# A change to a kernel

A Trainium2 kernel in Tile. Each change is traced through the code before it is run; then its result is given, and at the end why.

## The inputs

The reference program's inputs, by name, type and shape:

~~~text
x: float32 [3125, 256]
src: int32 [103125]
dst: int32 [103125]
edge_attr_16: float32 [103125, 16]
edge_attr_4: float32 [103125, 4]
L0_gnn_Wp: float32 [256, 256]
L0_gnn_a_src: float32 [1, 8, 32]
L0_gnn_a_trg: float32 [1, 8, 32]
L0_gnn_Wskip: float32 [256, 256]
L0_gnn_bias: float32 [256]
L0_mix_Wqkv: float32 [256, 768]
L0_mix_Wproj: float32 [256, 256]
L0_mix_bproj: float32 [256]
L0_mix_ln_g: float32 [256]
L0_mix_ln_b: float32 [256]
L0_mix_Wg1: float32 [256, 64]
L0_mix_bg1: float32 [64]
L0_mix_Wg2: float32 [64, 256]
L0_mix_bg2: float32 [256]
L0_ffn_gamma: float32 [256]
L0_ffn_beta: float32 [256]
L0_ffn_Wr: float32 [256, 8]
L0_ffn_br: float32 [8]
L0_ffn_W1: float32 [8, 256, 512]
L0_ffn_b1: float32 [8, 512]
L0_ffn_W2: float32 [8, 512, 256]
L0_ffn_b2: float32 [8, 256]
L1_gnn_W1: float32 [4, 64, 256]
L1_gnn_a1: float32 [4, 128]
L1_gnn_W2: float32 [256, 256]
L1_gnn_a2: float32 [512]
L1_mix_Wq: float32 [256, 256]
L1_mix_Wk: float32 [256, 256]
L1_mix_Wv: float32 [256, 256]
L1_mix_Wm: float32 [256, 256]
L1_mix_W1: float32 [512, 512]
L1_mix_W2: float32 [512, 256]
L1_mix_g1: float32 [256]
L1_mix_b1: float32 [256]
L1_mix_g2: float32 [256]
L1_mix_b2: float32 [256]
L1_ffn_sW1: float32 [256, 256]
L1_ffn_sb1: float32 [256]
L1_ffn_sW2: float32 [256, 128]
L1_ffn_sb2: float32 [128]
L1_ffn_sW3: float32 [128, 256]
L1_ffn_sb3: float32 [256]
L1_ffn_eW1: float32 [4, 256, 128]
L1_ffn_eb1: float32 [4, 128]
L1_ffn_eW2: float32 [4, 128, 64]
L1_ffn_eb2: float32 [4, 64]
L1_ffn_eW3: float32 [4, 64, 256]
L1_ffn_eb3: float32 [4, 256]
L1_ffn_gW: float32 [256, 4]
L1_ffn_gb: float32 [4]
L2_gnn_W: float32 [256, 256]
L2_gnn_att_src: float32 [4, 64]
L2_gnn_att_dst: float32 [4, 64]
L2_gnn_bias: float32 [256]
L2_gnn_gamma: float32 [256]
L2_gnn_beta: float32 [256]
L2_mix_Wq: float32 [256, 256]
L2_mix_Wkv: float32 [512, 256]
L2_mix_Wproj: float32 [256, 256]
L2_mix_bproj: float32 [256]
L2_ffn_Wr: float32 [256, 8]
L2_ffn_br: float32 [8]
L2_ffn_W1: float32 [8, 256, 256]
L2_ffn_b1: float32 [8, 256]
L2_ffn_g1: float32 [8, 256]
L2_ffn_be1: float32 [8, 256]
L2_ffn_m1: float32 [8, 256]
L2_ffn_v1: float32 [8, 256]
L2_ffn_W2: float32 [8, 256, 256]
L2_ffn_b2: float32 [8, 256]
L2_ffn_g2: float32 [8, 256]
L2_ffn_be2: float32 [8, 256]
L2_ffn_m2: float32 [8, 256]
L2_ffn_v2: float32 [8, 256]
L2_ffn_Wo: float32 [8, 256, 256]
L2_ffn_bo: float32 [8, 256]
L3_gnn_W_n: float32 [256, 256]
L3_gnn_attn_l: float32 [8, 32, 4]
L3_gnn_attn_r: float32 [8, 32, 4]
L3_gnn_attn_m: float32 [8, 16, 4]
L3_mix_kln_weight: float32 [8, 1, 32]
L3_mix_kln_bias: float32 [8, 1, 32]
L3_mix_vln_weight: float32 [8, 1, 32]
L3_mix_vln_bias: float32 [8, 1, 32]
L3_ffn_W1: float32 [256, 1024]
L3_ffn_b1: float32 [1024]
L3_ffn_Wg: float32 [1024, 8]
L3_ffn_bg: float32 [8]
L3_ffn_Wd: float32 [8, 1024, 256]
L3_ffn_bd: float32 [8, 256]
~~~

## The kernel

This version passes the check below. Parts that the changes do not touch are left out, as marked.

~~~python
from contextlib import ExitStack
import numpy as np
import concourse.bacc as bacc
import concourse.bass as bass
import concourse.tile as tile
from concourse import mybir
from concourse.bass_utils import run_bass_kernel_spmd
F32 = mybir.dt.float32
BF16 = mybir.dt.bfloat16
I32 = mybir.dt.int32
I16 = mybir.dt.int16
U8 = mybir.dt.uint8
AF = mybir.ActivationFunctionType
OP = mybir.AluOpType
# ... lines 15 to 19 left out
TP = 125
NT = N // TP
C = 256
# ... lines 23 to 31 left out
NS = -(-N // P)
GN = 5
NG = N // GN
SEG = 256
# ... lines 36 to 52 left out
class Net:
    def __init__(self, ctx, tc, ins):
# ... lines 55 to 59 left out
        self.norms = ctx.enter_context(tc.tile_pool(name="norms", bufs=7))
# ... lines 61 to 67 left out
        self.above = c.tile([P, P], F32, name="above")
        nc.vector.tensor_scalar(self.above, d, 0.0, None, op0=OP.is_gt)
# ... lines 70 to 77 left out
    def sort_edges(self):
# ... lines 79 to 81 left out
        with ExitStack() as s:
# ... lines 83 to 134 left out
            for k in range(NCH):
# ... lines 136 to 179 left out
                for j in range(CH):
                    st = nc.gpsimd.indirect_dma_start(
                        out=self.rec, out_offset=bass.IndirectOffsetOnAxis(ap=pos[:, j:j + 1], axis=0),
                        in_=rec[:, j, :], in_offset=None)
                    tc.declare_no_dep(st.ins, group="rec", reason="each edge has a place of its own")
                    tc.add_to_no_dep_group("rec", st.ins)
# ... lines 186 to 189 left out
        self.same = c.tile([P, NE], F32, name="same")
# ... lines 191 to 254 left out
        for i, (t0, nt) in enumerate(groups):
# ... lines 256 to 286 left out
    def gnn_nodes(self, name, xT, H, EC):
# ... lines 288 to 293 left out
        with ExitStack() as s:
# ... lines 295 to 299 left out
            for t in range(NT):
# ... lines 301 to 311 left out
                st = nc.gpsimd.indirect_dma_start(
                    out=self.eterm, out_offset=bass.IndirectOffsetOnAxis(ap=self.first_i[:, t:t + 1], axis=0),
                    in_=ed[:, t, :], in_offset=None)
                tc.declare_no_dep(st.ins, group="e_" + name, reason="each node has a row of its own")
                tc.add_to_no_dep_group("e_" + name, st.ins)
# ... lines 317 to 329 left out
    def gnn_edges(self, name, H, EC, slope, masked=False):
# ... lines 331 to 339 left out
        with ExitStack() as s:
# ... lines 341 to 347 left out
            for k in range(NCH):
# ... lines 349 to 384 left out
                nc.scalar.activation(f, f, AF.Exp)
                nc.vector.tensor_sub(l, l, m[:, 1:, :])
                nc.scalar.activation(l, l, AF.Exp)
# ... lines 388 to 414 left out
            nc.scalar.activation(x, x, AF.Exp)
# ... lines 416 to 429 left out
    def gnn_gather(self, att, sums, carry, H, eps=None, loop_slope=None):
# ... lines 431 to 434 left out
        with ExitStack() as s:
# ... lines 436 to 441 left out
            for t0 in range(0, NT, G):
# ... lines 443 to 450 left out
                if loop_slope is not None:
# ... lines 452 to 461 left out
                    both.append(own)
# ... lines 463 to 466 left out
                for g in both:
                    nc.vector.tensor_sub(g[:, :, HW:], g[:, :, HW:], top)
                    nc.scalar.activation(g[:, :, HW:], g[:, :, HW:], AF.Exp)
                    v = g[:, :, :HW].rearrange("p t (h d) -> p t h d", h=H)
                    nc.vector.tensor_mul(v, v, g[:, :, HW:][:, :, :, None].to_broadcast([TP, G, H, D + 1]))
                    vs.append(v)
# ... lines 473 to 480 left out
            if eps is not None:
# ... lines 482 to 492 left out
                nc.scalar.activation(seen, seen, AF.Exp)
# ... lines 494 to 542 left out
    def moments(self, src, group):
        nc = self.nc
        t0, nt = group
        mv = self.norms.tile([TP, 4, 2], F32, name="mv")
        for t in range(nt):
            st = self.norms.tile([TP, nc.vector.BN_STATS_DIM], F32, name="bn_st")
            nc.vector.bn_stats(st, src[:, t0 + t, :])
            nc.vector.bn_aggr(mv[:, t, :], st)
        return mv
    def normed(self, out, src, group, mv):
        nc = self.nc
        t0, nt = group
        rstd = self.norms.tile([TP, 4], F32, name="rstd")
        nc.scalar.activation(rstd[:, :nt], mv[:, :nt, 1], AF.Sqrt, bias=self.eps5[:TP], scale=1.0)
        nc.vector.reciprocal(rstd[:, :nt], rstd[:, :nt])
        for t in range(nt):
            nc.vector.tensor_scalar(out[:, t0 + t, :], src[:, t0 + t, :], mv[:, t, 0:1], rstd[:, t:t + 1],
                                    op0=OP.subtract, op1=OP.mult)
    def layernorm_twice(self, out, src, group):
        nc = self.nc
        w = self.norms
        t0, nt = group
        mv = w.tile([TP, 4, 2], F32, name="mv")
        for t in range(nt):
            st = w.tile([TP, nc.vector.BN_STATS_DIM], F32, name="bn_st")
            nc.vector.bn_stats(st, src[:, t0 + t, :])
            nc.vector.bn_aggr(mv[:, t, :], st)
        rstd = w.tile([TP, 4], F32, name="rstd")
        nc.scalar.activation(rstd[:, :nt], mv[:, :nt, 1], AF.Sqrt, bias=self.eps10[:TP], scale=1.0 + 1e-5)
        nc.vector.reciprocal(rstd[:, :nt], rstd[:, :nt])
        for t in range(nt):
            nc.vector.tensor_scalar(out[:, t0 + t, :], src[:, t0 + t, :], mv[:, t, 0:1], rstd[:, t:t + 1],
# ... lines 575 to 586 left out
        at = pool.tile([TP, n], F32, name="at_" + tag)
# ... lines 588 to 590 left out
    def top2(self, pool, v):
# ... lines 592 to 599 left out
        nc.scalar.activation(w2, w2, AF.Exp)
# ... lines 601 to 610 left out
    def exponents(self, pool, v):
# ... lines 612 to 617 left out
        nc.scalar.activation(p, p, AF.Exp)
# ... lines 619 to 651 left out
    def elu_plus_1(self, pool, out, p, tag):
        nc = self.nc
        shape = list(out.shape)
        e = pool.tile(shape, F32, name="elu_e" + tag)
        nc.scalar.activation(e, p, AF.Exp)
        r = pool.tile(shape, F32, name="elu_r" + tag)
        nc.scalar.activation(r, p, AF.Relu)
        nc.vector.scalar_tensor_tensor(out, e, 1.0, r, op0=OP.min, op1=OP.add)
    def mix0(self, x, xn, xT):
        nc, tc = self.nc, self.tc
        with ExitStack() as s:
# ... lines 663 to 692 left out
            with tc.tile_pool(name="m0k", bufs=1) as kp:
# ... lines 694 to 703 left out
                for m in range(KC):
                    nc.scalar.activation(kT[:, m, :], kT[:, m, :], AF.Exp, bias=mx[:, m:m + 1], scale=1.0)
# ... lines 706 to 793 left out
    def keys_values(self, c, w, x, xn, xT, wkv, work, add=lambda i: None):
# ... lines 795 to 797 left out
        with tc.tile_pool(name="la1", bufs=1, space=PSUM) as ps1, tc.tile_pool(name="la4", bufs=3, space=PSUM) as ps, \
# ... lines 799 to 806 left out
            for t in range(NT):
# ... lines 808 to 824 left out
                if t > 1 and need <= min(done, NT):
                    need = next(work, 0)
# ... lines 827 to 846 left out
    def mix1(self, x, xn, xT, work=iter(()), results=None):
        nc, tc = self.nc, self.tc
        with ExitStack() as s:
# ... lines 850 to 881 left out
                    p = ps.tile([TP, 2, C], F32, name="p_t")
# ... lines 883 to 886 left out
            def network(t0, nt):
# ... lines 888 to 891 left out
                    p = ps.tile([P, 512], F32, name="p_t")
# ... lines 893 to 898 left out
                for f in range(4):
                    p = ps.tile([P, 512], F32, name="p_q")
                    self.mm(p[:, :n], [(w1[:, k, f * P:(f + 1) * P], both[k]) for k in range(4)])
                    nc.scalar.activation(h[:, f, :n], p[:, :n], AF.Relu)
                for t in range(0, nt, 2):
                    m = min(2, nt - t)
                    p = ps.tile([TP, 2, C], F32, name="p_t")
# ... lines 906 to 914 left out
            for i in range(len(GROUPS) + 1):
                if i < len(GROUPS):
                    message(*GROUPS[i])
                next(work, None)
                if i:
                    network(*GROUPS[i - 1])
                next(work, None)
    def elu(self, w, att, t0=0, nt=NT):
# ... lines 923 to 948 left out
    def ffn1(self, x, xn, xT, weights):
        nc, tc = self.nc, self.tc
        E = 4
        with ExitStack() as s:
# ... lines 953 to 977 left out
            for i, (t0, nt) in enumerate(GROUPS):
# ... lines 979 to 982 left out
                for m in range(KC):
                    p = ps.tile([P, 512], F32, name="p_tr")
                    self.mm(p[:, :n], [(s1[:, k, m * P:(m + 1) * P], xT[:, k, cs]) for k in range(KC)])
                    nc.scalar.activation(h1[:, m, :n], p[:, :n], AF.Relu, bias=sb1[:, m:m + 1], scale=1.0)
# ... lines 987 to 989 left out
                nc.scalar.activation(h2[:, :n], p[:, :n], AF.Relu, bias=sb2[:, 0:1], scale=1.0)
                wf = turned(i)
                pairs = []
                for j in range(E // 2):
                    hs = []
                    for e in (2 * j, 2 * j + 1):
                        p = ps.tile([P, 512], F32, name="p_tr")
                        self.mm(p[:, :n], [(e1[:, e, k, :], xT[:, k, cs]) for k in range(KC)])
                        hs.append(w.tile([P, 512], F32, name="h1e"))
                        nc.scalar.activation(hs[-1][:, :n], p[:, :n], AF.Relu, bias=eb1[:, e, :], scale=1.0)
# ... lines 1000 to 1005 left out
                    nc.scalar.activation(pair[:, :n], p[:, :n], AF.Relu, bias=eb2[:, j:j + 1], scale=1.0)
                    nc.vector.tensor_mul(pair[:, :n], pair[:, :n], g[:, :n])
                    pairs.append(pair)
# ... lines 1009 to 1015 left out
    def gnn2_out(self, x, xn, att, weights, t0=0, nt=NT):
        nc = self.nc
        for b in range(t0, t0 + nt, 2):
# ... lines 1019 to 1024 left out
            mv = self.moments(a, (0, n))
            yield
            self.normed(a, a, (0, n), mv)
# ... lines 1028 to 1033 left out
    def mix2(self, x, xn, xT, work=iter(())):
        nc, tc = self.nc, self.tc
        with ExitStack() as s:
# ... lines 1037 to 1048 left out
            for i in range(len(GROUPS) + 1):
                if i < len(GROUPS):
                    msgs[i] = self.queries(w, ps, xT, wq, kv, den, finish, *GROUPS[i])
                next(work, None)
# ... lines 1053 to 1056 left out
                        p = ps.tile([TP, 2, C], F32, name="p_t")
# ... lines 1058 to 1068 left out
        g, be, m, var, b = (v[:, i] for i in range(5))
# ... lines 1070 to 1090 left out
        t0, nt = GROUPS[0]
# ... lines 1092 to 1097 left out
    def ffn2(self, x, xn, xT, weights, tail=None, between=None):
        nc, tc = self.nc, self.tc
        E = 8
        with ExitStack() as s:
# ... lines 1102 to 1105 left out
            wfs, mid, hid, mv = {}, {}, {}, {}
# ... lines 1107 to 1112 left out
            def layer(i, e, l, h):
# ... lines 1114 to 1116 left out
                for m in range(KC):
                    p = ps.tile([P, 512], F32, name="p_tr")
                    self.mm(p[:, :n], [((w1, w2)[l][:, e, k, m * P:(m + 1) * P], h[k]) for k in range(KC)])
                    nc.scalar.activation(o[:, m, :n], p[:, :n], AF.Relu, bias=b[:, e, m:m + 1], scale=g[:, e, m:m + 1])
# ... lines 1121 to 1124 left out
            def second(i, e):
                hid[i, e] = layer(i, e, 1, mid.pop((i, e)))
            def third(i, e):
                t0, nt = GROUPS[i]
                h = hid.pop((i, e))
# ... lines 1130 to 1148 left out
            def aside(i, e):
                if i + 1 < len(GROUPS):
                    t0, nt = GROUPS[i + 1]
                    if e == 0:
                        mv[i] = self.moments(x, GROUPS[i + 1])
                    if e == 1:
                        self.normed(xn, x, GROUPS[i + 1], mv[i])
# ... lines 1156 to 1165 left out
                if tail and i == 0:
                    for _ in range(3):
                        next(tail, None)
# ... lines 1169 to 1192 left out
        for t0, nt in GROUPS:
# ... lines 1194 to 1239 left out
        for t0 in range(0, NT, 2):
# ... lines 1241 to 1297 left out
class Dense(Net):
    def prepare(self, pool, xT):
# ... lines 1300 to 1302 left out
        with ExitStack() as s:
# ... lines 1304 to 1314 left out
            at = w.tile([TP, GN], F32, name="at")
# ... lines 1316 to 1368 left out
            while group:
# ... lines 1370 to 1378 left out
            ends = w.tile([TP, 2, 16], F32, name="ends")
            for i, op in enumerate((OP.max, OP.min)):
                nc.vector.tensor_reduce(ends[:, i, :], p_ends.rearrange("p t e -> p e t"), AX.X, op)
            p = ps.tile([16, 2, TP], F32, name="p_e")
            both = w.tile([16, 2], F32, name="both_ends")
            for i, op in enumerate((OP.max, OP.min)):
                nc.tensor.transpose(p[:, i, :], ends[:, i, :], self.ident[:TP, :TP])
# ... lines 1386 to 1408 left out
    def begin(self, pool, x, xn, xT):
        nc, tc = self.nc, self.tc
        self.ctx_d = self.dram.tile([P, KC * (P + 1)], F32, name="ctx_d")
        with ExitStack() as s:
# ... lines 1413 to 1419 left out
            next(checks)
# ... lines 1421 to 1435 left out
            next(checks, None)
# ... lines 1437 to 1440 left out
    def context_tile(self, w, ps, p_ctx, xT, wkv, t):
# ... lines 1442 to 1447 left out
        nc.scalar.activation(ek, p[:, :C], AF.Exp)
# ... lines 1449 to 1490 left out
    def counts(self, pieces, later):
# ... lines 1492 to 1494 left out
        B = 10
        with ExitStack() as s:
# ... lines 1497 to 1504 left out
            for i in range(2):
                seg.append(w.tile([P, P, 2 * B], BF16, name="oh_lo").rearrange("p a b -> p (a b)").bitcast(F32)[:TP].rearrange("p (g s) -> p g s", s=SEG))
                self.part_dma(nc.scalar if i else nc.sync, seg[i], self.seg_d[i])
            for i, name in enumerate(("lo_t", "key_t")):
# ... lines 1509 to 1516 left out
                by_edge.append(t)
# ... lines 1518 to 1528 left out
            for step, g0 in enumerate(order):
# ... lines 1530 to 1562 left out
                while done < (step + 1) * PIECES0 // steps:
                    next(work, None)
# ... lines 1565 to 1625 left out
    def node_pieces(self, nodes, name, xT, H, slope, w, ps, logs=None):
# ... lines 1627 to 1631 left out
        es = w.tile([P, NS, H], F32, name="es")
        nc.gpsimd.memset(es[:, NS - 1, :], 0.0)
        nc.gpsimd.memset(zs[:, NS - 1, :], 0.0)
        nc.gpsimd.memset(zs[:, :, HW:], 0.0)
        yield GROUPS[0][1]
        at = 0
        for t0, nt in GROUPS:
            cs = slice(t0 * TP, (t0 + nt) * TP)
            p = ps.tile([P, 512], F32, name="p_a")[:H, :nt * TP]
            self.mm(p, [(gw[:, k, C + H:], xT[:, k, cs]) for k in range(KC)])
            q = w.tile([64, 512], F32, name="hg")[:H, :nt * TP]
            nc.scalar.activation(q, p, AF.Exp, scale=1.0 - slope)
            nc.sync.dma_start(q_d[:, cs], q)
            if logs:
                e = w.tile([P, KC, 512], F32, name="gate")[:H, 0, :nt * TP]
                nc.scalar.activation(e, p, AF.Copy)
                nc.sync.dma_start(logs[1][:, cs], e)
            yield t0 + nt
            while at < NS and min((at + 1) * P, N) <= (t0 + nt) * TP:
                t, at = at, at + 1
                n = min(P, N - t * P)
                p = ps.tile([P, 512], F32, name="p_a")[:, :C + H]
                self.mm(p[:n], [(xT[:, k, t * P:t * P + n], gw[:, k, :C + H]) for k in range(KC)])
                zh = zs[:n, t, :HW].rearrange("p (h d) -> p h d", h=H)
                nc.scalar.activation(zh[:, :, :D], p[:n, :C].rearrange("p (h d) -> p h d", h=H), AF.Copy)
                nc.vector.tensor_copy(es[:n, t, :], p[:n, C:])
                yield t0 + nt + (4 if at < NS and min((at + 1) * P, N) > (t0 + nt) * TP else 0)
        nc.scalar.activation(bar, es, AF.Exp, scale=slope - 1.0)
        if logs:
            nc.gpsimd.tensor_copy(logs[0][:, 0], es)
            nc.gpsimd.tensor_scalar(logs[0][:, 1], es, slope - 1.0, None, op0=OP.mult)
        nc.scalar.activation(es, es, AF.Exp)
        nc.vector.tensor_scalar(es, es, 2.0 ** -30, None, op0=OP.mult)
        yield
        for h in range(H):
            zh = zs[:, :, h * (D + 1):(h + 1) * (D + 1)]
            nc.vector.tensor_mul(zh[:, :, :D], zh[:, :, :D], es[:, :, h:h + 1].to_broadcast([P, NS, D]))
            nc.vector.tensor_copy(zh[:, :, D], es[:, :, h])
            if h % 2:
                yield
    def dense_nodes(self, c, name, xT, H, slope):
        nodes = self.nodes(c, name, H)
        with self.tc.tile_pool(name="dn", bufs=1) as w, self.tc.tile_pool(name="dnp", bufs=4, space=PSUM) as ps:
            for _ in self.node_pieces(nodes, name, xT, H, slope, w, ps):
                pass
        return nodes
    def beside(self, c, name, xT, H, slope, mix):
        nodes = self.nodes(c, name, H)
        with self.tc.tile_pool(name="dn", bufs=1) as w, self.tc.tile_pool(name="dnp", bufs=1, space=PSUM) as ps:
            work = self.node_pieces(nodes, name, xT, H, slope, w, ps)
            mix(work)
            for _ in work:
                pass
        return nodes
    def weigh(self, w, q, bar, a, n, K, width=875):
        pt = w.tile([P, width], F32, name="pt")
        self.nc.vector.scalar_tensor_tensor(pt[:K, :n], q, bar, a[:K, :n], op0=OP.max, op1=OP.mult)
        return pt
    def count_tile(self, w, t, d0, n, loops, width=875):
        nc = self.nc
        K = min(P, N - t * P)
        a = w.tile([P, width], U8, name="a")
        nc.sync.dma_start(a[:K, :n], self.count_d[t, :K, d0:d0 + n])
        if loops:
            lo, hi = max(t * P, d0), min(t * P + K, d0 + n)
            if lo < hi:
                nc.vector.tensor_add(a[:K, lo - d0:hi - d0], a[:K, lo - d0:hi - d0], self.ident[:K, lo - t * P:hi - t * P])
        return a, K
    def dense_pairs(self, att, nodes, then):
        nc, tc = self.nc, self.tc
        H, D = 8, 32
        W = D + 1
        zs, bar, q_d, log_s, log_d = nodes
        ENGINES = {mybir.EngineType.PE, mybir.EngineType.DVE, mybir.EngineType.Activation, mybir.EngineType.Pool, mybir.EngineType.SP}
        with ExitStack() as s:
            wq = s.enter_context(tc.tile_pool(name="daq", bufs=3))
            wa = s.enter_context(tc.tile_pool(name="daa", bufs=4))
            wp = s.enter_context(tc.tile_pool(name="dap", bufs=4))
            wo = s.enter_context(tc.tile_pool(name="dao", bufs=2))
            we = s.enter_context(tc.tile_pool(name="dae", bufs=2))
            ps_n = s.enter_context(tc.tile_pool(name="dapn", bufs=3, space=PSUM))
            ps_f = s.enter_context(tc.tile_pool(name="dapf", bufs=2, space=PSUM))
            ps_t = s.enter_context(tc.tile_pool(name="dapt", bufs=1, space=PSUM))
            ps = s.enter_context(tc.tile_pool(name="dapp", bufs=2, space=PSUM))
            todo = []
            def piece():
                while todo:
                    try:
                        return next(todo[0])
                    except StopIteration:
                        todo.pop(0)
            def split(nt):
                k = 3 if nt == 9 else 4
                return [(a, k) for a in range(0, nt, k)]
            def products(accs, ps, name, t0, nt, h0, t, K, pts):
                for b, (a, k) in enumerate(split(nt)):
                    if t == 0:
                        accs.append(ps.tile([P, 512], F32, name=name))
                    for i in range(2):
                        z = (h0 + i) * W
                        nc.tensor.matmul(accs[b][64 * i:64 * i + 64, :k * TP], zs[:K, t, z:z + 64], pts[i][:K, a * TP:(a + k) * TP],
                                         start=(t == 0), stop=(t == NS - 1))
            def finish(accs, t0, nt, h0):
                os = []
                for acc, (a, k) in zip(accs, split(nt)):
# ... lines 1737 to 1742 stand in the diff
                            nc.tensor.transpose(p[:, j, :], o[:, j * TP:(j + 1) * TP], self.ident)
                        yield
                        v = p[:, :k].rearrange("p t (j d) -> p t j d", d=64)
                        inv = wo.tile([TP, 4, 2], F32, name="inv")[:, :k]
                        nc.vector.tensor_scalar(inv, v[:, :, :, D], 1e-30, None, op0=OP.max)
                        nc.vector.reciprocal(inv, inv)
# ... lines 1749 to 1755 stand in the diff
                (t0, nt), h0 = near[u]
                qs[u, i] = wq.tile([P, 9 * TP], F32, name="q_head")[:, :nt * TP]
                nc.sync.dma_start(qs[u, i], dview(q_d, (h0 + i) * N + t0 * TP, [[0, P], [1, nt * TP]]))
            def near_counts(n):
                (t0, nt), _ = near[n // NS]
                counts[n] = self.count_tile(wa, n % NS, t0 * TP, nt * TP, False, 9 * TP)
            def near_weigh(n):
                u, t = divmod(n, NS)
                (_, nt), h0 = near[u]
                a, K = counts.pop(n)
                pts[n] = [self.weigh(wp, qs[u, i][:K], bar[:K, t, h0 + i:h0 + i + 1], a, nt * TP, K, width=9 * TP) for i in range(2)]
            def near_sums(n):
                u, t = divmod(n, NS)
                (t0, nt), h0 = near[u]
                if t == 0:
                    accs[u] = []
                products(accs[u], ps_n, "p_n", t0, nt, h0, t, min(P, N - t * P), pts.pop(n))
                if t == NS - 1:
                    finish(accs.pop(u), t0, nt, h0)
            f0, nf = FAR0
            nq = nf * TP
            def far_rows(u, i):
                logs[u, i] = wq.tile([P, nq], F32, name="q_log")
                nc.sync.dma_start(logs[u, i], dview(log_d, (2 * u + i) * N + f0 * TP, [[0, P], [1, nq]]))
            def far_counts(m):
                t = m % NS
                K = min(P, N - t * P)
                fars[m] = wa.tile([P, nq], BF16, name="a_far", bufs=3)
                nc.sync.dma_start(fars[m][:K], self.far_d[t, :K, :])
            def far_weigh(m):
                u, t = divmod(m, NS)
                K = min(P, N - t * P)
                a = fars.pop(m)
                out = []
                for i in range(2):
                    h = slice(2 * u + i, 2 * u + i + 1)
                    f = wp.tile([P, nq], F32, name="pt_far")
                    nc.scalar.activation(f[:K], logs[u, i][:K], AF.Relu, bias=log_s[:K, 0, t, h])
                    nc.scalar.activation(f[:K], f[:K], AF.Exp, bias=log_s[:K, 1, t, h], scale=1.0 - 0.2)
                    nc.gpsimd.tensor_tensor(f[:K], f[:K], a[:K], OP.mult)
                    out.append(f)
                far_pts[m] = out
            def far_sums(m):
                u, t = divmod(m, NS)
                if t == 0:
                    far_accs[u] = []
                products(far_accs[u], ps_f, "p_f", f0, nf, 2 * u, t, min(P, N - t * P), far_pts.pop(m))
                if t == NS - 1:
                    finish(far_accs.pop(u), f0, nf, 2 * u)
            near = [(c, h0) for c in NEAR0 for h0 in range(0, H, 2)]
            NN, NF = len(near) * NS, H // 2 * NS
            qs, counts, pts, accs, logs, fars, far_pts, far_accs = ({} for _ in range(8))
            with tc.manual_schedule(engines=ENGINES):
                near_rows(0, 0)
                near_counts(0)
                near_rows(0, 1)
                for i in range(2):
                    far_rows(0, i)
                for m in range(2):
                    far_counts(m)
                for n in range(1, 3):
                    near_counts(n)
                m = 0
                for n in range(NN + 1):
                    if n < NN:
                        u, t = divmod(n, NS)
                        near_weigh(n)
                        if n + 3 < NN:
                            near_counts(n + 3)
                        if t in (12, NS - 1) and u + 1 < len(near):
                            near_rows(u + 1, int(t > 12))
                    if m <= NF and 9 * n >= 16 * m:
                        if m < NF:
                            far_weigh(m)
                            if m + 2 < NF:
                                far_counts(m + 2)
                            v, k = divmod(m, NS)
                            if v + 1 < H // 2:
                                if k == 12:
                                    far_rows(v + 1, 0)
                                if k == NS - 1:
                                    far_rows(v + 1, 1)
                        if m:
                            far_sums(m - 1)
                        m += 1
                    if n:
                        near_sums(n - 1)
                    piece()
                while todo:
                    piece()
    def dense(self, att, nodes, then, loops=False, early=None):
        nc, tc = self.nc, self.tc
        H, D = 4, 64
        W = D + 1
        zs, bar, q_d = nodes
        with ExitStack() as s:
            wq = s.enter_context(tc.tile_pool(name="daq", bufs=6))
            wa = s.enter_context(tc.tile_pool(name="daa", bufs=4))
            wp = s.enter_context(tc.tile_pool(name="dap", bufs=7))
            wo = s.enter_context(tc.tile_pool(name="dao", bufs=1))
            ps1 = s.enter_context(tc.tile_pool(name="dap1", bufs=1, space=PSUM))
            ps = s.enter_context(tc.tile_pool(name="dapp", bufs=2, space=PSUM))
            work = iter(())
            for t0, nt in ((0, 6), (6, 6), (12, 6), (18, 7)):
                d0, n = t0 * TP, nt * TP
                half = (nt + 1) // 2
                banks = [(0, half * TP), (half * TP, n)]
                qs = []
                for i in range(4):
                    qs.append(wq.tile([P, 875], F32, name="q_head"))
                    nc.scalar.dma_start(qs[i][:, :n], dview(q_d, i * N + d0, [[0, P], [1, n]]))
                acc = [ps1.tile([P, 2, 512], F32, name=f"acc{i}") for i in range(3)]
                with tc.manual_schedule(engines={mybir.EngineType.PE}):
                    for t in range(NS):
                        a, K = self.count_tile(wa, t, d0, n, loops)
                        pts = [self.weigh(wp, qs[i][:K, :n], bar[:K, t, i:i + 1], a, n, K) for i in range(4)]
                        st = dict(start=(t == 0), stop=(t == NS - 1))
                        for i0 in (0, 2):
                            for b, (b0, b1) in enumerate(banks):
                                for i in range(i0, i0 + 2):
                                    nc.tensor.matmul(acc[i // 2][64 * (i % 2):64 * (i % 2) + 64, b, :b1 - b0],
                                                     zs[:K, t, i * W:i * W + 64], pts[i][:K, b0:b1], **st)
                        for b, (b0, b1) in enumerate(banks):
                            for i in range(4):
                                z = i * W + D
                                nc.tensor.matmul(acc[2][32 * i:32 * i + 32, b, :b1 - b0],
                                                 zs[:K, t, z:z + 32], pts[i][:K, b0:b1], **st)
                        next(work, None)
                for _ in work:
                    pass
                os = []
                for i, p in enumerate(acc):
                    o = wo.tile([P, 2, 512], F32, name=f"o{i}")
                    for b, (b0, b1) in enumerate(banks):
                        nc.scalar.activation(o[:, b, :b1 - b0], p[:, b, :b1 - b0], AF.Copy)
                    os.append(o)
                if early and t0 + nt == NT:
                    early(ps)
                for t in range(nt):
                    b, at = divmod(t, half)
                    p = ps.tile([TP, 3, P], F32, name="p_o")
                    for i, o in enumerate(os):
                        nc.tensor.transpose(p[:, i, :], o[:, b, at * TP:(at + 1) * TP], self.ident)
                    inv = wo.tile([TP, 4], F32, name="inv")
                    v = p[:, :2, :].rearrange("p i (j d) -> p (i j) d", d=64)
                    den = p[:, 2, :].rearrange("p (i j) -> p i j", j=32)[:, :, 0]
                    nc.vector.tensor_scalar(inv, den, 1e-30, None, op0=OP.max)
                    nc.vector.reciprocal(inv, inv)
                    o = att[:, t0 + t, :].rearrange("p (h d) -> p h d", h=4)
                    nc.vector.tensor_mul(o, v, inv[:, :, None].to_broadcast([TP, 4, D]))
                work = then(t0, nt)
            if early:
                return work
            for _ in work:
                pass
    def dense_one(self, x, name, xT, slope):
        nc, tc = self.nc, self.tc
        with ExitStack() as s:
            c = s.enter_context(tc.tile_pool(name="da", bufs=1))
            zs, bar, q_d = self.dense_nodes(c, name, xT, 1, slope)
            q = c.tile([P, N], F32, name="q_all")
            nc.scalar.dma_start(q, dview(q_d, 0, [[0, P], [1, N]]))
            wa = s.enter_context(tc.tile_pool(name="daa", bufs=4))
            wp = s.enter_context(tc.tile_pool(name="dap", bufs=6))
            wo = s.enter_context(tc.tile_pool(name="dao", bufs=4))
            ps = s.enter_context(tc.tile_pool(name="dapp", bufs=2, space=PSUM))
            for t0, nt in GROUPS:
                d0, n = t0 * TP, nt * TP
                acc = [ps.tile([TP, C + 1], F32, name=f"acc{i}") for i in range(nt)]
                for t in range(NS):
                    a, K = self.count_tile(wa, t, d0, n, False)
                    pt = self.weigh(wp, q[:K, d0:d0 + n], bar[:K, t, :], a, n, K)
# ... lines 1928 to 1936 left out
    def edge_weights(self, c):
# ... lines 1938 to 1959 left out
        return src, dst, attn_m, gw, c.tile([TP, NT, EC], F32, name="er"), dst_d
    def edge_attention(self, x, xT, weights, pieces, then):
# ... lines 1962 to 1965 left out
        src, dst, attn_m, gw, er, dst_d = weights
        table = self.dram.tile([N, W], F32, name="tab3")
        with ExitStack() as s:
            with ExitStack() as s2:
# ... lines 1970 to 1973 left out
                for t in range(NT):
# ... lines 1975 to 1979 left out
                    nc.vector.tensor_copy(er[:, t, :], p[:, C + EC:])
# ... lines 1981 to 1995 left out
            def piece():
                while work:
                    try:
                        return next(work[0])
                    except StopIteration:
                        work.pop(0)
# ... lines 2002 to 2029 left out
            def products(i):
                p_m = ps.tile([P, 2 * P], F32, name="p_m")
                for t in [None] + here[i]:
                    for q in range(4):
# ... lines 2034 to 2039 left out
                        elif strips(i, t)[0] <= q < strips(i, t)[1]:
                            nc.tensor.matmul(p_m[s, :], er[:, t, :], hots[i, t][:, qs], start=False, stop=(t == last))
# ... lines 2042 to 2048 left out
            def weights(i):
# ... lines 2050 to 2060 left out
                nc.scalar.activation(weight, e, AF.Exp, scale=1.0 / 3.0)
# ... lines 2062 to 2077 left out
            def divide(i):
                c0, n = steps[i]
                for t in here[i]:
                    if cols[t][1] <= c0 + n:
# ... lines 2082 to 2088 left out
                        for t0, nt in ENDS:
                            if t0 + nt == t + 1:
                                work.append(then(wt, pst, t0, nt))
            last = len(steps)
            with tc.manual_schedule(engines={mybir.EngineType.PE, mybir.EngineType.DVE}):
# ... lines 2094 to 2116 left out
                while work:
                    piece()
    def route(self, c, one, nj):
# ... lines 2120 to 2124 left out
        with ExitStack() as s:
# ... lines 2126 to 2170 left out
            for i, op in enumerate((OP.bitwise_and, OP.logical_shift_right)):
# ... lines 2172 to 2175 left out
                digits.append(d)
# ... lines 2177 to 2234 left out
    def hidden3(self, w, ps, x, room, t0, nt, weights, ones, hid_d):
# ... lines 2236 to 2239 left out
        _, xn, xT = room
        mv = w.tile([TP, nt, 2], F32, name="mv")
        for t in range(nt):
            st = w.tile([TP, nc.vector.BN_STATS_DIM], F32, name="bn_st", bufs=2)
            nc.vector.bn_stats(st, x[:, t0 + t, :])
            nc.vector.bn_aggr(mv[:, t, :], st)
        rstd = w.tile([TP, nt], F32, name="rstd")
        nc.scalar.activation(rstd, mv[:, :, 1], AF.Sqrt, bias=self.eps5[:TP], scale=1.0)
        nc.vector.reciprocal(rstd, rstd)
        for t in range(nt):
            nc.vector.tensor_scalar(xn[:, t, :], x[:, t0 + t, :], mv[:, t, 0:1], rstd[:, t:t + 1],
# ... lines 2251 to 2275 left out
        prob = self.softmax(w, v)
        _, one = self.first_max(w, prob, "1")
        nc.vector.tensor_copy(ones[:, t0:t0 + nt, :], one)
        nc.vector.tensor_mul(one, one, prob)
        share = w.tile([TP, 4], F32, name="share")
        nc.vector.tensor_reduce(share[:, :nt], one, AX.X, OP.add)
        self.part_dma(nc.sync, hid_d[t0 * TP:(t0 + nt) * TP, HID + 1:].rearrange("(t p) f -> p t f", p=TP), x[:, t0:t0 + nt, :])
        yield
        for t in range(nt):
            for i in range(2):
                p = ps.tile([P, 512], F32, name="p_h")
                for f in range(4):
                    nc.tensor.transpose(p[:TP, f * P:(f + 1) * P], h[:, 4 * i + f, t * TP:(t + 1) * TP], self.ident)
                row = w.tile([P, 513], F32, name="hid_row", bufs=4)[:TP]
                nc.scalar.activation(row[:, :512], p[:TP], AF.Copy)
                if i:
                    nc.scalar.activation(row[:, 512:], share[:, t:t + 1], AF.Copy)
                self.part_dma(nc.scalar, hid_d[(t0 + t) * TP:(t0 + t + 1) * TP, i * 512:(i + 1) * 512 + i], row[:, :512 + i])
                yield
    def routed3(self, ones, hid_d, parts, out):
        nc, tc = self.nc, self.tc
        E, F = 8, 8
        NJ = (N + E * (P - 1)) // P
        y_d = self.dram.tile([N + NJ * P, C], F32, name="y_d")
        with ExitStack() as s:
            c = s.enter_context(tc.tile_pool(name="r3", bufs=1))
            more = c.tile([P, F - len(parts), E * C], F32, name="w_d")
            wd = list(parts)
            for f in range(len(parts), F):
                wd.append(more[:, f - len(parts), :])
                self.part3(nc.scalar if f % 2 else nc.sync, wd[f], f)
            bd = self.matrix_rows(c, "L3_ffn_bd")
            node, to, mats = self.route(c, ones, NJ)
            w = s.enter_context(tc.tile_pool(name="r3x", bufs=3))
            ps = s.enter_context(tc.tile_pool(name="r3q", bufs=2, space=PSUM))
            mat, hts, hrs = {}, {}, {}
            def rows(j):
                hr = hrs[j] = w.tile([P, HID + 1 + C], F32, name="hid_tile", bufs=4)
                nc.gpsimd.indirect_dma_start(out=hr, out_offset=None, in_=hid_d,
                                             in_offset=bass.IndirectOffsetOnAxis(ap=node[:, j:j + 1], axis=0))
                hts[j] = w.tile([P, F, P], F32, name="hid_t", bufs=2)
                for i in range(2):
                    p = ps.tile([P, 4, P], F32, name="p_t")
                    for f in range(4):
                        nc.tensor.transpose(p[:, f, :], hr[:, (4 * i + f) * P:(4 * i + f + 1) * P], self.ident)
                    if i:
                        nc.vector.tensor_copy(hts[j][:, 4:, :], p)
                    else:
                        nc.scalar.activation(hts[j][:, :4, :], p, AF.Copy)
            def products(j):
                mat[j] = nc.values_load(mats[0:1, j:j + 1], engines=(mybir.EngineType.PE, mybir.EngineType.DVE), min_val=0, max_val=(E - 1) * C)
                q = ps.tile([P, C], F32, name="p_q")
                self.mm(q, [(hts[j][:, f, :], wd[f][:, bass.ds(mat[j], C)]) for f in range(F)])
                y = w.tile([P, C], F32, name="y_tile")
                nc.vector.tensor_add(y, q, bd[:, bass.ds(mat[j], C)])
                nc.vector.scalar_tensor_tensor(y, y, hrs[j][:, HID:HID + 1], hrs[j][:, HID + 1:], op0=OP.mult, op1=OP.add)
                self.scatter(y_d, to, j, y, "y3")
            with tc.manual_schedule(engines={mybir.EngineType.PE, mybir.EngineType.DVE}):
                for j in range(NJ + 1):
                    if j < NJ:
                        rows(j)
                    if j:
                        products(j - 1)
            for i, q in enumerate((nc.sync, nc.scalar)):
                a, b = i * 1536, (i + 1) * 1536
                q.dma_start(out[a:b, :].rearrange("(p t) f -> p (t f)", t=24), y_d[a:b, :].rearrange("(p t) f -> p (t f)", t=24))
            nc.gpsimd.dma_start(out[3072:N, :], y_d[3072:N, :])
    def matrix_rows(self, pool, name):
        E, n = self.ins[name].shape
        t = pool.tile([P, E * n], F32, name="m_" + name)
        self.nc.scalar.dma_start(t, dview(self.ins[name], 0, [[0, P], [1, E * n]]))
        return t
    def gate0_weights(self, c, hold):
        E = 8
        return (self.weight(c, "L0_ffn_Wr"), self.row(c, "L0_ffn_br"), self.vec(c, "L0_ffn_gamma"), self.vec(c, "L0_ffn_beta"),
                c.tile([TP, 2, NT, E], BF16, name="one_e"), hold.tile([TP, 2, NT], F32, name="share"))
    def outputs0(self, w, ps, x, xn, xT, xn_d, skip, gate, t0, nt):
        nc = self.nc
        E = 8
        wskip, bias = skip
# ... lines 2356 to 2375 stand in the diff
            if k < nt:
                t = t0 + k
                ys[k] = ps.tile([P, 512], F32, name="p_o")[:TP, :C]
                self.mm(ys[k], [(xT[:, i, t * TP:(t + 1) * TP], wskip[:, i, :]) for i in range(KC)] + [(self.ones[:1, :TP], bias)])
            yield
        rstd = w.tile([TP, 9], F32, name="rstd")
        nc.scalar.activation(rstd[:, :nt], mv[:, :nt, 1], AF.Sqrt, bias=self.eps10[:TP], scale=1.0 + 1e-5)
        yield
        nc.vector.reciprocal(rstd[:, :nt], rstd[:, :nt])
        parts = [(a, min(4 if nt == 8 else 3, nt - a)) for a in range(0, nt, 4 if nt == 8 else 3)]
        for a, na in parts:
            for k in range(a, a + na):
                t = t0 + k
                nc.vector.tensor_scalar(xn[:, t, :], x[:, t, :], mv[:, k, 0:1], rstd[:, k:k + 1], op0=OP.subtract, op1=OP.mult)
            self.part_dma(nc.sync, xn_d.rearrange("(p t) f -> p t f", p=TP)[:, t0 + a:t0 + a + na, :], xn[:, t0 + a:t0 + a + na, :])
            yield
            for k in range(KC):
                p = ps.tile([P, 512], F32, name="p_o")
                for t in range(na):
                    nc.tensor.transpose(p[:, t * TP:(t + 1) * TP], xn[:, t0 + a + t, k * P:(k + 1) * P], self.ident[:TP, :TP])
                yield
                nc.vector.tensor_scalar(xT[:, k, (t0 + a) * TP:(t0 + a + na) * TP], p[:, :na * TP], g[:, k:k + 1], b[:, k:k + 1],
                                        op0=OP.mult, op1=OP.add)
        yield
        p = ps.tile([P, 512], F32, name="p_o")[:TP, :nt * E].rearrange("p (t e) -> p t e", e=E)
        for t in range(nt):
            self.mm(p[:, t, :], [(xT[:, k, (t0 + t) * TP:(t0 + t + 1) * TP], wr[:, k, :]) for k in range(KC)])
        yield
        v = w.tile([TP, 9, E], F32, name="score", bufs=1)[:, :nt, :]
        nc.vector.tensor_add(v, p, br[:, None, :].to_broadcast([TP, nt, E]))
        tops = []
        for i in range(2):
            m, one = self.first_max(w, v, "12"[i])
            tops.append(m)
            nc.vector.tensor_copy(ones[:, i, ts, :], one)
            yield
            if not i:
                nc.vector.scalar_tensor_tensor(v, one, -BIG, v, op0=OP.mult, op1=OP.add)
        m1, m2 = tops
        nc.vector.tensor_sub(m2, m2, m1)
        nc.scalar.activation(m2, m2, AF.Exp)
        yield
        yield
        nc.vector.tensor_scalar(m1, m2, 1.0, None, op0=OP.add)
        nc.vector.reciprocal(share[:, 0, ts], m1)
        nc.vector.tensor_mul(share[:, 1, ts], m2, share[:, 0, ts])
        yield
    def routed0_weights(self, c):
        nc, ins = self.nc, self.ins
        E = 8
        w1 = c.tile([P, KC, 2, E, C], F32, name="w1_0")
        w2 = c.tile([P, 4, E, C], F32, name="w2_0")
        b1 = c.tile([P, 2, E, C], F32, name="b1_0")
        for e in range(E):
            for k in range(KC):
                (nc.sync if e % 2 else nc.scalar).dma_start(w1[:, k, :, e, :], ins["L0_ffn_W1"][e, k * P:(k + 1) * P].rearrange("p (i f) -> p i f", i=2))
        for i in range(2):
            nc.scalar.dma_start(b1[:, i], dview(ins["L0_ffn_b1"], i * C, [[0, P], [2 * C, E], [1, C]]))
        for e in range(E):
            (nc.scalar if e % 2 else nc.sync).dma_start(w2[:, :, e, :], ins["L0_ffn_W2"][e].rearrange("(k p) f -> p k f", p=P))
        return w1, w2, b1, self.matrix_rows(c, "L0_ffn_b2")
    def routed0(self, x, xn, xT, xn_d, gate, weights):
        nc, tc = self.nc, self.tc
        E = 8
        NJ = (2 * N + E * (P - 1)) // P
        y_d = self.dram.tile([2 * N + NJ * P, C], F32, name="y0_d")
        _, _, g, b, ones, share = gate
        w1, w2, b1, b2 = weights
        with ExitStack() as s:
            c = s.enter_context(tc.tile_pool(name="r0", bufs=1))
            node, to, mats = self.route(c, ones.rearrange("p i t e -> p (i t) e"), NJ)
            w1v, w2v, b1v = (a.rearrange(q) for a, q in ((w1, "p k i e f -> p k i (e f)"), (w2, "p k e f -> p k (e f)"),
                                                        (b1, "p i e f -> p i (e f)")))
            w = s.enter_context(tc.tile_pool(name="r0x", bufs=2))
            ps = s.enter_context(tc.tile_pool(name="r0q", bufs=2, space=PSUM))
            xrs, pxs, xts, mat, hts, hs = {}, {}, {}, {}, {}, {}
            def fetch(j):
                xrs[j] = w.tile([P, C], F32, name="x_tile", bufs=5)
                nc.gpsimd.indirect_dma_start(out=xrs[j], out_offset=None, in_=xn_d,
                                             in_offset=bass.IndirectOffsetOnAxis(ap=node[:, j:j + 1], axis=0))
# ... lines 2456 to 2471 left out
                p = ps.tile([P, 4, P], F32, name="p_t")
# ... lines 2473 to 2506 left out
    def scatter(self, y_d, to, j, y, group):
        st = self.nc.gpsimd.indirect_dma_start(out=y_d, out_offset=bass.IndirectOffsetOnAxis(ap=to[:, j:j + 1], axis=0),
                                               in_=y, in_offset=None)
        self.tc.declare_no_dep(st.ins, group=group, reason="each place has a row of its own")
        self.tc.add_to_no_dep_group(group, st.ins)
# ... lines 2512 to 2516 left out
        self.xn_all = pool.tile([P, NT, C], F32, name="xn")
        xn = self.xn_all[:TP]
        xT = pool.tile([P, KC, N], F32, name="xT")
        x_v = x_in.rearrange("(t p) c -> p t c", p=TP)
        for i, (t0, nt) in enumerate(((0, 4), (4, 4), (8, 8), (16, 9))):
# ... lines 2522 to 2530 left out
    def layers(self, x, xn, xT, out, late):
# ... lines 2532 to 2555 left out
        norms = self.ffn2_norms(late.enter_context(tc.tile_pool(name="bn2", bufs=1)))
# ... lines 2557 to 2564 left out
        with tc.tile_pool(name="layer3", bufs=1) as lp:
# ... lines 2566 to 2568 left out
            with tc.tile_pool(name="edges", bufs=1, reuse_waits="tile") as ep:
                rest = []
                def between():
                    right.close()
                    rest.extend((self.edge_weights(ep), self.mix3_weights(ep), self.route3_weights(ep)))
                with tc.tile_pool(name="ffn2", bufs=1, reuse_waits="tile") as wp:
                    self.ffn2(x, xn, xT, self.ffn2_weights(wp, norms), tail, between)
                edge, mix, hid = rest
# ... lines 2577 to 2649 left out
    at = np.arange(NR)[:, None] * ROW + np.arange(SEG)[None]
# ... lines 2651 to 2689 left out
~~~

## The check

Each version is built for the chip and then run in the instruction-level simulator with its race detector on. The run must end, and the outputs must be finite and agree with the reference within bounds. A version can fail by a data race, a semaphore race, a deadlock, NaN or inf, wrong values, a read of memory that it has not written, or a refusal by the build. The simulator fills memory that was never written with NaN and refuses most reads of bytes that still belong to an earlier tile. Tile gives a tile its slot at its first write; tiles of one tag take their slots in the order in which the code first writes them, while other ready work may be reordered; a deadlock over slots is found when the kernel is built.

## Change 1, to the kernel above

~~~diff
--- before.py
+++ after.py
@@ -1737,6 +1737,8 @@
                     os.append(wo.tile([P, 4 * TP], F32, name="o", bufs=4))
                     nc.scalar.activation(os[-1][:, :k * TP], acc[:, :k * TP], AF.Copy)
                 def rest():
+                    yield
+                    yield
                     for o, (a, k) in zip(os, split(nt)):
                         p = ps_t.tile([P, 4, P], F32, name="p_t")[:TP]
                         for j in range(k):
@@ -1749,7 +1751,7 @@
                         nc.vector.tensor_mul(att[:, t0 + a:t0 + a + k, h0 * D:(h0 + 2) * D].rearrange("p t (j d) -> p t j d", d=D),
                                              v[:, :, :, :D], inv[:, :, :, None].to_broadcast([TP, k, 2, D]))
                         yield
-                todo.append(rest())
+                todo.insert(0, rest())
                 if h0 + 2 == H:
                     todo.append(then(we, ps, t0, nt))
             def near_rows(u, i):
@@ -2356,20 +2358,20 @@
         wr, br, g, b, ones, share = gate
         ts = slice(t0, t0 + nt)
         mv = w.tile([TP, 9, 2], F32, name="mv")
-        ys, es, rs = {}, {}, {}
-        for k in range(nt + 3):
-            if k >= 3:
-                t = t0 + k - 3
-                r = rs.pop(k - 3)
-                nc.vector.scalar_tensor_tensor(r, es.pop(k - 3), 1.0, r, op0=OP.min, op1=OP.add)
-                nc.vector.scalar_tensor_tensor(x[:, t, :], r, -1.0, x[:, t, :], op0=OP.add, op1=OP.add)
+        ys, es = {}, {}
+        for k in range(nt + 4):
+            if k >= 4:
+                t = t0 + k - 4
+                nc.vector.scalar_tensor_tensor(xn[:, t, :], es.pop(k - 4), 1.0, xn[:, t, :], op0=OP.min, op1=OP.add)
+                nc.vector.scalar_tensor_tensor(x[:, t, :], xn[:, t, :], -1.0, x[:, t, :], op0=OP.add, op1=OP.add)
                 st = self.norms.tile([TP, nc.vector.BN_STATS_DIM], F32, name="bn_st")
                 nc.vector.bn_stats(st, x[:, t, :])
-                nc.vector.bn_aggr(mv[:, k - 3, :], st)
+                nc.vector.bn_aggr(mv[:, k - 4, :], st)
             if 2 <= k < nt + 2:
-                es[k - 2], rs[k - 2] = (w.tile([TP, C], F32, name="elu_" + n) for n in "er")
-                for o, f in ((es, AF.Exp), (rs, AF.Relu)):
-                    nc.scalar.activation(o[k - 2], xn[:, t0 + k - 2, :], f)
+                t = t0 + k - 2
+                es[k - 2] = w.tile([TP, C], F32, name="elu_e", bufs=3)
+                nc.scalar.activation(es[k - 2], xn[:, t, :], AF.Exp)
+                nc.scalar.activation(xn[:, t, :], xn[:, t, :], AF.Relu)
             if 1 <= k < nt + 1:
                 t = t0 + k - 1
                 nc.vector.tensor_add(xn[:, t, :], xn[:, t, :], ys.pop(k - 1))
~~~

### Trace

1. The hunks, in order.
- Hunk 1: two bare `yield`s at the head of `rest()`. The transposes from `o` (pool `dao`, tag `o`, `bufs=4`) into `p_t` (pool `dapt`, one PSUM bank) are traced two `piece()` calls later.
- Hunk 2: `todo.append(rest())` becomes `todo.insert(0, rest())`. This alters the trace order of `rest()` against an earlier `rest()` and against `then(we, ps, t0, nt)`. It touches `att`, `o`, `p_t`, `inv`.
- Hunk 3: in `outputs0` the loop runs `nt + 4` trips, and the last stage lags 4 instead of 3. Tag `elu_r` goes, `elu_e` gets `bufs=3`, and `Relu` and the `min`/`add` work in place on `xn[:, t, :]`.

2. Slots of `elu_e`. Tile j is written at trip j+2 and last read at trip j+4, in the first block of that trip.
- k=2 writes e0, k=3 writes e1, k=4 reads e0 and then writes e2.
- k=5 reads e1 and writes e3, which needs the slot of e0, read at k=4.
- With nt=9, k=10 writes e8, k=12 reads it, and the range ends at 12.

At most two tiles wait for their reader when a third is written, so three slots suffice. Each reader whose slot is reused is traced a full trip before the write that reuses it. The keyword `bufs=` on a tile is used the same way for `o` and `a_far`. If `w` is `we` (`bufs=2`), space goes from 2+2 slots of 1 KiB to 3 slots, a decrease.

3. Values on `xn[:, t, :]`.
- Trip j+1: `tensor_add(xn, xn, ys.pop(k - 1))` on VectorE.
- Trip j+2: `Exp` into `es`, then `Relu` in place, both on ScalarE. Does `Relu` overwrite the input of `Exp`? `Exp` is traced first, and Tile records read-then-write on the tile `xn_all`, so the pair is ordered.
- Trip j+4: `xn = min(e, 1) + relu`, then `x = (xn - 1) + x`.

These are the formulas of the old code, with `r` replaced by `xn`. All operands are F32 in SBUF starting at partition 0, so no two inputs start in different quadrants.

4. Does anyone need the old `xn` afterwards? Before the change `xn[:, t]` kept the pre-activation sum. After the loop, `tensor_scalar(xn[:, t, :], x[:, t, :], mv[:, k, 0:1], rstd...)` overwrites every `t` of the group from `x`, before `part_dma` to `xn_d` and before the transposes read it. The ELU scratch value is never seen. `mv[:, k - 4, :]` covers 0..nt-1 for k=4..nt+3, which is what `mv[:, :nt, 1]` reads. The `ys` stage is unchanged.

5. Timing of `finish`. `NS` is 25: the final copies cover 3072 rows plus a tail, groups end at tile 25, so N=3125 and ceil(3125/128)=25. `near_sums(n - 1)` has t=24 at n=25(u+1), so near finishes fall at n=25, 50, 75 and onward. `far_sums(m - 1)` finishes at m=25, 50, 75, 100, that is n ≥ 16m/9: n=45, 89, 134, 178. `NEAR0` and `FAR0` are left out. `split` admits 9 or multiples of 4, `p_n` has 3 banks and `p_f` has 2, and NF=100 steps need about 178 trips. This fits two near groups (NN=200) and a far group of 8. Which near group has 9 tiles is not printed.

6. Length of `rest()`. It takes 2 idle pieces plus 2 per chunk, so 6 pieces for nt=8 and 8 for nt=9. One more call is spent on `StopIteration`, which moves straight to the next entry. Inserted at the head at trip n, it emits its last `tensor_mul` at n+5 or n+7.

7. Can a new `rest()` preempt an unfinished one? The danger is a pause at the `yield` between the transposes and the reads of `p`. The newcomer would then need the single `p_t` slot while its reader is traced later, under `manual_schedule`.
- Far finish at n=45: pieces run 45..50, the last `tensor_mul` being the sixth. At n=50, `near_sums(49)` inserts a new `rest()` before `piece()`. The far one has had pieces 45 (idle), 46 (idle), 47 (transposes, chunk 0), 48 (`tensor_mul`, chunk 0) and 49 (transposes, chunk 1). It is paused at the inner `yield`, with `p` written and unread.
- The near finish at n=25 ended by n=32, so nothing delayed or shifted the far one.

8. Check of the trip for m=25. The test `9 * n >= 16 * m` allows one step per trip and m lags no further, since 16/9 > 1. For m=25 it needs 9n ≥ 400: n=44 gives 396 and n=45 gives 405. At n=45 `far_sums(24)` has t = 24 = NS-1 and calls `finish`. `piece()` of the same trip consumes the first new `yield`. The count of step 7 stands. Without the two yields the far `rest()` would run 45..48 and be complete before 50, and with `append` it would keep the head. The two edits together open the gap.

9. Following the preemption.
- n=50, 51: the near `rest()` idles at the head. The far one does not advance, since `piece()` returns `next(todo[0])`.
- n=52: the near `rest()` runs `p = ps_t.tile([P, 4, P], F32, name="p_t")` and its first transpose. The tile is 4·128·4 = 2048 bytes, one bank, and `dapt` has `bufs=1`.
- The slot is held by far chunk 1, whose readers `tensor_scalar(inv, v[:, :, :, D], ...)` and `tensor_mul(att..., v[:, :, :, :D], ...)` are traced only after the near `rest()` is exhausted, at n=56 or 58.
- n=53: the near `tensor_scalar(inv, ...)` on VectorE waits on the near transposes, which wait on the release of the slot, which waits on the far VectorE reads.

10. Can reordering break the cycle? Tile may reorder other ready work, and the far reads are ready. But the loop sits inside `with tc.manual_schedule(engines=ENGINES)`, with DVE among the engines. Its body is not printed. The hand-interleaved `piece()` calls use it to pin trace order. Separately, tag `inv` has tiles first written in code order: the near `inv` of n=53 is written before the far chunk-1 `inv`, which is allocated on resumption. The far `tensor_mul` needs that later `inv`, so it cannot precede the near `tensor_scalar`, which needs the near `p`. The cycle closes through tag order alone.

11. Remaining places. At n=50 the `o` tag holds far chunks whose transposes are both traced, so new copies get slots. At n=100 and n=200, `then` is appended behind the `rest()` at the head, so `att` is written first. The near finish at n=175 and far finish at n=178 form a second overlap: pieces 175, 176 idle, 177 transposes, and the far `rest()` is inserted at 178, which repeats the cycle on `p_t`.

12. Weighing. Hunk 3 closes on slots, order and values. Hunks 1 and 2 together leave a written, unread `p_t` tile in its only slot at n=50. The next `p_t` write depends on a reader that tag order on `inv` places after it. This holds on every schedule, does not depend on which near group has 9 tiles, and recurs at n=178. A slot deadlock is found when the kernel is built, so the forecast is a deadlock before any simulation.

Verdict before the run: it deadlocks (chance of passing: 4 in 100).

### Result

The version deadlocked.

~~~text
DeadlockException: Deadlock detected!
Tile p_t_4793 (needed by I-4794, InstMatmult from kernel.py::1745) is waiting for a slot of tag 'p_t' (without tag= or offset=, a tile's tag is its name) of pool 'dapt' (bufs=1); all of that tag's slots are held by p_t_4715.
Tile pt_far_4865 (needed by I-4866, InstActivation from kernel.py::1795) is waiting for a slot of tag 'pt_far' (without tag= or offset=, a tile's tag is its name) of pool 'dap' (bufs=4); all of that tag's slots are held by pt_far_4773, pt_far_4777, pt_far_4819, pt_far_4823.
Tile a_4847 (needed by I-4848, InstDMACopy from kernel.py::1694) is waiting for a slot of tag 'a' (without tag= or offset=, a tile's tag is its name) of pool 'daa' (bufs=4); all of that tag's slots are held by a_4756, a_4771, a_4801, a_4817.
If the tiles on a line above must be live at the same time, raise bufs= for their tag or give some of them another tag.
  line 2687, in kernel: with tile.TileContext(nc) as tc:
~~~

## Trying a fix

Steps 7 and 9 found it: `p_t_4793`, wanted by I-4794 at line 1745, is the preempting `rest()`'s tile; `p_t_4715` is the paused one's unread tile in `dapt`. The `pt_far` and `a` lines are likely the backlog. Each `rest()` must follow earlier ones, yet precede the `then` of its own group.

~~~diff
--- before.py
+++ after.py
@@ -1714,5 +1714,5 @@
             ps_t = s.enter_context(tc.tile_pool(name="dapt", bufs=1, space=PSUM))
             ps = s.enter_context(tc.tile_pool(name="dapp", bufs=2, space=PSUM))
-            todo = []
+            todo, rests = [], []
             def piece():
                 while todo:
@@ -1752,5 +1752,6 @@
                                              v[:, :, :, :D], inv[:, :, :, None].to_broadcast([TP, k, 2, D]))
                         yield
-                todo.insert(0, rest())
+                rests.append(rest())
+                todo.insert(sum(g in rests for g in todo), rests[-1])
                 if h0 + 2 == H:
                     todo.append(then(we, ps, t0, nt))
~~~

At n=50 the far `rest()` keeps the head and reads its last `p_t` before the near one begins; n=178 behaves alike. Tag `o` is the new risk: at n=178 at most two near chunks await transposes and the far group adds two, which fits `bufs=4`. The far one ends near n=188, before n=200. A paused `then` holds no `p_t`. The in-place ELU has not yet been simulated, but its order and three slots hold. Chance of passing: 88 in 100.

The patched version passed the check.

The patched version passes, so the `p_t` deadlock is gone and the `outputs0` rewrite agrees in simulation; no hunk of the change was tested alone, and nothing was run on a chip. The patch cures the fault and keeps both new `yield`s and the lead over `then`. It gives up preemption among `rest()`s. "Each `rest()` must follow earlier ones" is too strong: the conflict needs one paused with `p_t` unread. The trip numbers rest on left-out `NEAR0`, `FAR0` and `N`.

## Why change 1 failed

The check gives the rule: tiles of one tag are first written in the order in which the code writes them. A one-slot tag therefore blocks for good when the next tile's readers come, through `inv`, before the reads that would release the slot.

The pause between transposes and reads, and the single slot, were there before the change. `todo.append(rest())` protected them, because a started `rest()` kept the head of `todo` until it ended.

On a chip. The build stops while the instructions are being ordered, so no program exists and nothing reaches a chip.

The trace in hindsight. Step 7 decided it, and steps 9 and 10 closed the cycle. One clause of step 3 is false: not all operands are in SBUF, since `ys[k]` is a `ps.tile` in PSUM. The verdict does not rest on it. The trips 45, 89, 134, 178 and 52, 56, 58 recount correctly.

Step 5 inferred `N` (and so `NS`), `NEAR0` and `FAR0`, whose defining lines are left out. Step 10 guessed what `manual_schedule` pins, but its `inv` argument stands without that.

Step 8's "The two edits together open the gap" holds for n=50. By count, `insert` alone would also pause a `rest()` on unread transposes at 177 and be overtaken at 178 (not run).

By count, two `rest()`s still stand in `todo` together at 178 in the patched version, but the later one is placed behind the earlier one, so the cycle that step 11 foresees there does not form. Its pass keeps the `outputs0` rewrite, which bears out in the simulator what steps 2 to 4 say of slots, order and values.

To carry over. When a change alters the order in which interleaved generators are resumed, list each `yield` that lies between a tile's first write and its last read. Then count by trip whether another generator can ask for the same tag while all its `bufs` slots are held at such a pause.
